# A change to a kernel

A Trainium2 kernel in raw Bass. Each change is traced through the code before it is run; then its result is given, and at the end why.

## The inputs

From the reference program:

~~~python
kernel_name = 'mk_cond_resid_d2_seqx_r4_0cd306'
~~~

The reference program's inputs, by name, type and shape:

~~~text
x: float32 [128, 64, 512]
itok_B_0_7: int32 [128]
fside_8xS_0: float32 [8, 64]
itok_B_0_6: int32 [128]
L0_cond_weights: float32 [8, 64, 64]
L1_cond_W: float32 [512, 512]
L1_cond_A: float32 [8, 16, 512]
L1_cond_Bm: float32 [8, 512, 16]
L1_cond_scalings: float32 [8]
~~~

## The kernel

This version passes the check below.

~~~python
from contextlib import ExitStack
import concourse.bass as bass
from concourse import mybir
F32 = mybir.dt.float32
F32R = mybir.dt.float32r
BF16 = mybir.dt.bfloat16
I32 = mybir.dt.int32
ALU = mybir.AluOpType
ACT = mybir.ActivationFunctionType
AX_X = mybir.AxisListType.X
ds = bass.ds
def cond_residual_layers(nc, x, subject, bias, adapter, w, W, A, Bm, scal, out):
    B, C, T = x.shape
    S = w.shape[0]
    K, R, _ = A.shape
    P = 128
    TC = T // P
    G = 4
    GR = G * R
    assert 2 * C == P and T % P == 0 and T * 4 == 2048 and GR <= 64 and K == S == 8
    PAIRS = B // 2
    MIXED = K // 2
    XR = 4
    OR = 4
    AHEAD = 6
    HELD = 4
    W_BATCH, W_AHEAD, W_SUBJECT, W_PLACE = 0, 2, 4, 6
    HEAD = 4
    BODY = 8
    BODIES = 6
    TAIL = HEAD + BODY * BODIES
    assert PAIRS == 64 and BODIES == K - 2 and TAIL % 4 == 0 and TAIL <= PAIRS - MIXED
    with ExitStack() as ctx:
        def sb(name, shape, dt=F32):
            return ctx.enter_context(nc.sbuf_tensor(name, shape, dt))
        def sem(name):
            return ctx.enter_context(nc.semaphore(name))
        m_hi = sb("m_hi", [P, K * TC * T], F32R)
        m_lo = sb("m_lo", [P, K * TC * T], F32R)
        wt = sb("wt", [P, TC, T])
        b_parts = sb("b_parts", [P, T], F32R)
        a_f = sb("a_f", [GR, T])
        a_parts = sb("a_parts", [P, T], F32R)
        b_nat = sb("b_nat", [P, K, TC * R])
        b_dup = sb("b_dup", [P, TC, P // R, R])
        x_ring = sb("x_ring", [P, XR, T])
        o_ring = sb("o_ring", [P, OR, T])
        w_nat = o_ring
        p_all = sb("p_all", [P, S, C])
        bias_all = sb("bias_all", [P, S, C])
        p_pair = sb("p_pair", [P, XR, C])
        bias_pair = sb("bias_pair", [P, XR, P])
        x1 = sb("x1", [P, 2, TC, P])
        x1_hi = sb("x1_hi", [P, HELD, TC, P], F32R)
        x1_lo = sb("x1_lo", [P, HELD, TC, P], F32R)
        m_f = sb("m_f", [P, 2, T])
        ident = sb("ident", [P, P])
        before = sb("before", [P, P])
        ones = sb("ones", [P, P])
        before_b = sb("before_b", [P, P], BF16)
        ones_b = sb("ones_b", [P, P], BF16)
        ident_b = sb("ident_b", [P, P], BF16)
        ident_halves = sb("ident_halves", [P, C])
        scal_all = sb("scal_all", [P, K])
        neg = sb("neg", [P, 2])
        iota_i = sb("iota_i", [P, B], I32)
        iota = sb("iota", [P, B])
        pid_i = sb("pid_i", [P, 1], I32)
        ids_i = sb("ids_i", [P, 2], I32)
        ids = sb("ids", [P, 2])
        vals = sb("vals", [P, 3], BF16)
        onehot = sb("onehot", [P, K], BF16)
        cnt_i = sb("cnt_i", [P, 2, K], I32)
        even_odd = sb("even_odd", [P, 2, K])
        key = sb("key", [P, K])
        prec = sb("prec", [P, K, K])
        prec_n = sb("prec_n", [P, 2, K, K])
        at_place = sb("at_place", [P, K, K])
        start = sb("start", [P, 2, K])
        last = sb("last", [P, K])
        quant = sb("quant", [P, 3, K])
        quant_b = sb("quant_b", [P, 3])
        small = sb("small", [P, 2])
        place = sb("place", [P, B], BF16)
        table = sb("table", [1, PAIRS * 8], I32)
        order = sb("order", [1, K], I32)
        order_f = sb("order_f", [1, K])
        ps = ctx.enter_context(nc.psum_tensor("ps", [P, 8, 512], F32))
        b_turned_at = ps[:, 4, :].rearrange("p (c n) -> p n c", c=TC)
        def l0_banks(u):
            return 6 * (u % 2)
        ids_in = sem("ids_in")
        subject_in = sem("subject_in")
        w_in = [sem(f"w_in{c}") for c in range(TC)]
        w0_in = sem("w0_in")
        bias_in = sem("bias_in")
        bnat_in = sem("bnat_in")
        scal_in = sem("scal_in")
        consts = sem("consts")
        consts_b = sem("consts_b")
        p_ready = sem("p_ready")
        dve_step = sem("dve_step")
        oh_ready = sem("oh_ready")
        counted = sem("counted")
        place_ready = sem("place_ready")
        batches_tabled = sem("batches_tabled")
        others_tabled = sem("others_tabled")
        order_ready = sem("order_ready")
        batches_ready = sem("batches_ready")
        others_ready = sem("others_ready")
        wt_turned = sem("wt_turned")
        wt_copied = sem("wt_copied")
        b_nat_ready = sem("b_nat_ready")
        b_dupped = sem("b_dupped")
        b_turned = sem("b_turned")
        b_rounded = sem("b_rounded")
        b_ready = sem("b_ready")
        warmed = sem("warmed")
        a_in = sem("a_in")
        a_rounded = sem("a_rounded")
        a_ready = sem("a_ready")
        m_summed = sem("m_summed")
        m_added = sem("m_added")
        m_hi_ready = sem("m_hi_ready")
        m_ready = sem("m_ready")
        x_in = [sem(f"x_in{i}") for i in range(XR)]
        pair_ready = sem("pair_ready")
        l0_done = sem("l0_done")
        x1_ready = sem("x1_ready")
        x1_hi_ready = sem("x1_hi_ready")
        x1_lo_ready = sem("x1_lo_ready")
        l1_done = sem("l1_done")
        out_ready = sem("out_ready")
        out_odd_ready = sem("out_odd_ready")
        even_out = [sem(f"even_out{i}") for i in range(OR)]
        odd_out = [sem(f"odd_out{i}") for i in range(OR)]
        def at_least(eng, s, v):
            if not isinstance(v, int) or v > 0:
                eng.wait_ge(s, v)
        def pairs(eng, step, head=HEAD):
            for j in range(head):
                step(j, j, None)
            with eng.Fori(0, BODIES) as n:
                for u in range(BODY):
                    step(n * BODY + (head + u), (head + u) % 8, n)
            for j in range(head + BODY * BODIES, PAIRS):
                step(j, j % 8, None)
        def tiles_of(j, u, n):
            if n is not None:
                return {5: [(n + 2, 0)], 7: [(n + 2, 1)], 1: [(n + 2, 2)], 3: [(n + 2, 3)]}.get(u, [])
            return {1: [(1, 0)], 2: [(1, 1)], 3: [(1, 2), (1, 3)]}.get(j, [])
        def split_at(j, u, n):
            if n is not None:
                return {4: [(n + 1, 3)], 6: [(n + 2, 0)], 0: [(n + 2, 1)], 2: [(n + 2, 2)]}.get(u, [])
            return {2: [(1, 0)], 3: [(1, 1)], TAIL: [(K - 1, 3)]}.get(j, [])
        def makes_parts(j, u, n):
            if n is None:
                return 1 if j == 0 else None
            return n + 2 if u == HEAD else None
        def n_of_mixed(j):
            return j - (PAIRS - MIXED) if isinstance(j, int) and j >= PAIRS - MIXED else None
        def words(eng, regs, where, most):
            eng.load(regs, where)
            return [eng.snap(r, min_val=0, max_val=most) for r in regs]
        def after(j, u, each):
            return j * (each // XR) + (each - each // XR * (u % XR))
        block = ctx.enter_context(nc.Block())
        @block.sync
        def _(sp):
            with nc.allow_non_contiguous_dma(reason="indices, one per partition"):
                sp.dma_start(ids_i[:, 0:1], adapter.rearrange("(b a) -> b a", a=1)).then_inc(ids_in, 16)
            sp.dma_start(b_nat[:], Bm.rearrange("k (p c) r -> p k (c r)", c=TC)).then_inc(bnat_in, 16)
            for half in range(2):
                sp.dma_start(p_all[C * half:C * half + C], w.rearrange("s c d -> c s d")).then_inc(w0_in, 16)
            def load_w(c):
                cols = slice(c * P, c * P + P)
                sp.dma_start(w_nat[:, :, cols], W[:, cols].rearrange("(o p) t -> p o t", p=P)).then_inc(w_in[c], 16)
            load_w(0)
            load_w(1)
            regs = [sp.alloc_register(f"sp_word{i}") for i in range(4)]
            def load_a(i):
                k, = words(sp, regs[:1], order[0:1, ds(i, 1)], K - 1)
                at_least(sp, a_ready, i)
                sp.dma_start(a_f[:], A[ds(k, 1)].to_broadcast([G, R, T])).then_inc(a_in, 16)
            def load_x(j, slot, b):
                at_least(sp, l0_done, j - XR + 1)
                for half in range(2):
                    sp.dma_start(x_ring[C * half:C * half + C, slot, :], x[ds(b[half], 1)]
                                 .rearrange("b c t -> (b c) t")).then_inc(x_in[slot], 16)
            sp.wait_ge(order_ready, 1)
            load_a(0)
            load_w(2)
            sp.dma_start(bias_all[:], bias.rearrange("s d -> (s d)").rearrange("(a n) -> a n", a=1)
                         .to_broadcast([P, S * C]).rearrange("p (s d) -> p s d", s=S)).then_inc(bias_in, 16)
            load_w(3)
            sp.wait_ge(batches_ready, 1)
            for j in range(XR):
                load_x(j, j, words(sp, regs[:2], table[0:1, j * 8:j * 8 + 2], B - 1))
            load_a(1)
            for j in range(XR, AHEAD):
                load_x(j, j % XR, words(sp, regs[:2], table[0:1, j * 8:j * 8 + 2], B - 1))
            def step(j, u, n):
                if n is not None and u == HEAD - 1:
                    load_a(n + 2)
                more = not isinstance(j, int) or j + AHEAD < PAIRS
                b = words(sp, regs[:4 if more else 1], table[0:1, ds(j * 8, 4 if more else 1)], B - 1)
                if more:
                    load_x(j + AHEAD, (u + AHEAD) % XR, b[W_AHEAD:W_AHEAD + 2])
                sp.wait_ge(out_ready, j + 1)
                sp.dma_start(out[ds(b[0], 1)].rearrange("b c t -> (b c) t"),
                             o_ring[0:C, u % OR, :]).then_inc(even_out[u % OR], 16)
            pairs(sp, step, HEAD - 1)
            for slot in range(OR):
                sp.wait_ge(even_out[slot], 16 * (PAIRS // OR))
                sp.wait_ge(odd_out[slot], 16 * (PAIRS // OR))
        @block.gpsimd
        def _(pool):
            nc.gpsimd.iota(iota_i[:], [[1, B]], base=0, channel_multiplier=0).then_inc(consts, 1)
            nc.gpsimd.iota(pid_i[:], [[0, 1]], base=0, channel_multiplier=1).then_inc(consts, 1)
            nc.gpsimd.memset(ones[:], 1.0).then_inc(consts, 1)
            nc.gpsimd.memset(ident[:], 0.0).then_inc(consts, 1)
            pool.wait_ge(consts, 4)
            nc.gpsimd.affine_select(out=before[:], in_=ones[:], compare_op=ALU.is_gt, fill=0.0, base=0,
                                    pattern=[[1, P]], channel_multiplier=-1).then_inc(consts, 1)
            nc.gpsimd.affine_select(out=ident[:], in_=ident[:], compare_op=ALU.not_equal, fill=1.0, base=0,
                                    pattern=[[-1, P]], channel_multiplier=1).then_inc(consts, 1)
            nc.gpsimd.memset(neg[:], 0.0).then_inc(consts, 1)
            pool.wait_ge(consts, 7)
            nc.gpsimd.affine_select(out=neg[:, 0:1], in_=neg[:, 0:1], compare_op=ALU.is_gt, fill=-1.0,
                                    base=2 * R, pattern=[[0, 1]], channel_multiplier=-1).then_inc(consts, 1)
            nc.gpsimd.affine_select(out=neg[:, 1:2], in_=neg[:, 1:2], compare_op=ALU.is_gt, fill=-1.0,
                                    base=R, pattern=[[0, 1]], channel_multiplier=-1).then_inc(consts, 1)
            pool.wait_ge(consts, 9)
            nc.gpsimd.affine_select(out=neg[:, 1:2], in_=neg[:, 1:2], compare_op=ALU.is_gt, fill=0.0,
                                    base=2 * R, pattern=[[0, 1]], channel_multiplier=-1).then_inc(consts, 1)
            pool.wait_ge(consts, 10)
            nc.gpsimd.affine_select(out=neg[:, 1:2], in_=neg[:, 1:2], compare_op=ALU.is_gt, fill=-1.0,
                                    base=3 * R, pattern=[[0, 1]], channel_multiplier=-1).then_inc(consts, 1)
            nc.gpsimd.memset(b_dup[:], 0.0).then_inc(consts, 1)
            pool.wait_ge(consts, 12)
            nc.gpsimd.memset(a_parts[GR:P, :].bitcast(F32), 0.0).then_inc(consts, 1)
            pool.wait_ge(consts, 13)
            pool.wait_ge(bnat_in, 16)
            pool.wait_ge(scal_in, 16)
            nc.gpsimd.tensor_tensor(b_nat[:], b_nat[:], scal_all[:].unsqueeze(2).to_broadcast([P, K, TC * R]),
                                    ALU.mult).then_inc(b_nat_ready, 1)
            pool.wait_ge(b_nat_ready, 1)
            regs = [pool.alloc_register(f"pool_word{i}") for i in range(2)]
            def dup_b(i):
                k, = words(pool, regs[:1], order[0:1, ds(i, 1)], K - 1)
                at_least(pool, b_turned, i)
                nc.gpsimd.tensor_copy(b_dup[:, :, 0:G, :], b_nat[:, ds(k, 1), :].rearrange("p k (c r) -> p (k c) r", c=TC)
                                      .unsqueeze(2).to_broadcast([P, TC, G, R])).then_inc(b_dupped, 1)
            pool.wait_ge(order_ready, 1)
            dup_b(0)
            pool.wait_ge(w0_in, 32)
            pool.wait_ge(consts_b, 4)
            nc.gpsimd.tensor_tensor(p_all[:], p_all[:], ident_halves[:].unsqueeze(1).to_broadcast([P, S, C]),
                                    ALU.add).then_inc(p_ready, 1)
            pool.wait_ge(b_dupped, 1)
            pool.wait_ge(p_ready, 1)
            pool.wait_ge(others_ready, 2)
            def step(j, u, n):
                place_at = n + 2 if n is not None and u == HEAD else 1 if n is None and j == 1 else None
                if place_at is not None:
                    dup_b(place_at)
                    pool.wait_ge(b_dupped, place_at + 1)
                slot = u % XR
                at_least(pool, x1_ready, j - XR + 1)
                s = words(pool, regs, table[0:1, ds(j * 8 + W_SUBJECT, 2)], S - 1)
                def place_p(half):
                    rows = slice(C * half, C * half + C)
                    nc.gpsimd.tensor_copy(p_pair[rows, slot, :], p_all[rows, ds(s[half], 1), :]
                                          .rearrange("p s d -> p (s d)")).then_inc(pair_ready, 1)
                at_least(pool, pair_ready, j * 4)
                place_p(1)
                pool.wait_ge(pair_ready, j * 4 + 1)
                place_p(0)
                if isinstance(j, int) and j == 0:
                    pool.wait_ge(bias_in, 16)
                for half in range(2):
                    nc.gpsimd.tensor_copy(bias_pair[:, slot, C * half:C * half + C], bias_all[:, ds(s[half], 1), :]
                                          .rearrange("p s d -> p (s d)")).then_inc(pair_ready, 1)
            pairs(pool, step)
        @block.vector
        def _(dve):
            steps = [0]
            def did(ins):
                steps[0] += 1
                ins.then_inc(dve_step, 1)
                return steps[0]
            def need(number):
                dve.wait_ge(dve_step, number)
            def tt(o, a, b, op):
                return did(nc.vector.tensor_tensor(o, a, b, op))
            counts, earlier = ps[:, 0, 0:K], ps[:, 0, K:2 * K]
            over_k = [P, K, K]
            dve.wait_ge(consts, 2)
            iota_done = did(nc.vector.tensor_copy(iota[:], iota_i[:]))
            dve.wait_ge(consts, 6)
            nc.vector.tensor_copy(ones_b[:], ones[:]).then_inc(consts_b, 1)
            nc.vector.tensor_copy(before_b[:], before[:]).then_inc(consts_b, 1)
            nc.vector.tensor_copy(ident_b[:], ident[:]).then_inc(consts_b, 1)
            nc.vector.tensor_tensor(ident_halves[:], ident[:, 0:C], ident[:, C:2 * C], ALU.add).then_inc(consts_b, 1)
            dve.wait_ge(ids_in, 16)
            need(did(nc.vector.tensor_copy(ids[:, 0:1], ids_i[:, 0:1])))
            nc.vector.tensor_scalar(onehot[:], iota[:, 0:K], ids[:, 0:1], None, ALU.is_equal).then_inc(oh_ready, 1)
            dve.wait_ge(counted, 1)
            key_done = did(nc.vector.scalar_tensor_tensor(out=key[:], in0=counts, scalar=float(K), in1=iota[:, 0:K],
                                                          op0=ALU.mult, op1=ALU.subtract))
            cnt_done = did(nc.vector.tensor_copy(cnt_i[:, 0], counts))
            need(key_done)
            prec_done = tt(prec[:], key[:].unsqueeze(1).to_broadcast(over_k), key[:].unsqueeze(2).to_broadcast(over_k),
                           ALU.is_gt)
            need(cnt_done)
            odd_done = did(nc.vector.tensor_scalar(cnt_i[:, 1], cnt_i[:, 0], 1, None, ALU.bitwise_and))
            need(prec_done)
            place_of_done = did(nc.vector.tensor_reduce(quant[:, 1, :], prec[:], AX_X, ALU.add))
            need(odd_done)
            did(nc.vector.tensor_copy(even_odd[:, 1], cnt_i[:, 1]))
            even_done = tt(even_odd[:, 0], counts, cnt_i[:, 1], ALU.subtract)
            need(place_of_done)
            at_done = tt(at_place[:], quant[:, 1, :].unsqueeze(1).to_broadcast(over_k),
                         iota[:, 0:K].unsqueeze(2).to_broadcast(over_k), ALU.is_equal)
            need(even_done)
            prec_n_done = [tt(prec_n[:, h], prec[:], even_odd[:, h].unsqueeze(1).to_broadcast(over_k), ALU.mult)
                           for h in range(2)][-1]
            need(at_done)
            at_done = tt(at_place[:], at_place[:], iota[:, 0:K].unsqueeze(1).to_broadcast(over_k), ALU.mult)
            need(prec_n_done)
            start_done = did(nc.vector.tensor_reduce(start[:].rearrange("p h k -> p (h k)"),
                                                     prec_n[:].rearrange("p h k m -> p (h k) m"), AX_X, ALU.add))
            need(at_done)
            order_done = did(nc.vector.tensor_reduce(order_f[:], at_place[0:1], AX_X, ALU.add))
            need(start_done)
            tt(quant[:, 0, :], start[:, 0], earlier, ALU.add)
            left_done = tt(start[:, 1], start[:, 1], start[:, 0], ALU.subtract)
            need(order_done)
            nc.vector.tensor_copy(order[:], order_f[:]).then_inc(order_ready, 1)
            whole_done = did(nc.vector.tensor_reduce(small[:, 0:1], even_odd[:, 0], AX_X, ALU.add))
            last_done = tt(last[:], even_odd[:, 0], earlier, ALU.is_equal)
            did(nc.vector.tensor_copy(vals[:, 0:1], pid_i[:]))
            need(whole_done)
            need(did(nc.vector.scalar_tensor_tensor(out=start[:, 1], in0=start[:, 1], scalar=small[:, 0:1],
                                                    in1=even_odd[:, 0], op0=ALU.add, op1=ALU.subtract)))
            need(tt(quant[:, 2, :], last[:], start[:, 1], ALU.mult))
            need(tt(quant[:], quant[:], onehot[:].unsqueeze(1).to_broadcast([P, 3, K]), ALU.mult))
            dve.wait_ge(subject_in, 16)
            did(nc.vector.tensor_copy(vals[:, 1:2], ids_i[:, 1:2]))
            need(did(nc.vector.tensor_reduce(quant_b[:], quant[:], AX_X, ALU.add)))
            did(nc.vector.tensor_copy(vals[:, 2:3], quant_b[:, 1:2]))
            nc.vector.tensor_scalar(place[:], iota[:], quant_b[:, 2:3], quant_b[:, 0:1],
                                    ALU.subtract, ALU.is_equal).then_inc(place_ready, 1)
            dve.wait_ge(batches_tabled, 1)
            rows_of = table[:].rearrange("a (j e) -> a j e", e=8)
            batches = ps[0:1, 1, 0:B].rearrange("a (j h) -> a j h", h=2)
            did(nc.vector.tensor_copy(rows_of[:, :, W_BATCH:W_BATCH + 2], batches))
            need(did(nc.vector.tensor_copy(rows_of[:, 0:PAIRS - AHEAD, W_AHEAD:W_AHEAD + 2], batches[:, AHEAD:, :])))
            nc.vector.memset(small[:, 1:2], 0.0).then_inc(batches_ready, 1)
            def a_split(i):
                dve.wait_ge(a_rounded, i + 1)
                nc.vector.scalar_tensor_tensor(out=a_parts[0:GR, :], in0=a_parts[0:GR, :], scalar=neg[0:GR, 0:1], in1=a_f[:],
                                               op0=ALU.mult, op1=ALU.add).then_inc(a_ready, 1)
            def b_split(i):
                dve.wait_ge(b_rounded, i + 1)
                nc.vector.scalar_tensor_tensor(out=b_parts[:], in0=b_parts[:], scalar=neg[:, 1:2], in1=b_turned_at,
                                               op0=ALU.mult, op1=ALU.add).then_inc(b_ready, 1)
            def m_add(t, chunk):
                dve.wait_ge(m_summed, t + 1)
                if isinstance(t, int) and t < TC:
                    dve.wait_ge(wt_copied, t + 1)
                at_least(dve, m_ready, t - 1)
                nc.vector.tensor_tensor(m_f[:, chunk % 2], ps[:, 4 + chunk % 2, :], wt[:, chunk, :],
                                        ALU.add).then_inc(m_added, 1)
            def m_split(t, chunk):
                dve.wait_ge(m_hi_ready, t + 1)
                cols = ds(t * T, T) if not isinstance(t, int) else slice(t * T, t * T + T)
                nc.vector.tensor_tensor(m_lo[:, cols], m_f[:, chunk % 2], m_hi[:, cols], ALU.subtract).then_inc(m_ready, 1)
            def x1_add(j, u):
                dve.wait_ge(l0_done, j + 1)
                at_least(dve, x1_lo_ready, j - 1)
                bank = l0_banks(u)
                nc.vector.tensor_tensor(x1[:, u % 2].rearrange("p c (h d) -> p c h d", h=2),
                                        ps[:, bank:bank + 2, 0:TC * C].rearrange("p h (c d) -> p c h d", c=TC),
                                        bias_pair[:, u % XR, :].rearrange("p (h d) -> p h d", h=2).unsqueeze(1)
                                        .to_broadcast([P, TC, 2, C]), ALU.add).then_inc(x1_ready, 1)
            def x1_split(j, u):
                dve.wait_ge(x1_hi_ready, j + 1)
                nc.vector.tensor_tensor(x1_lo[:, u % HELD], x1[:, u % 2], x1_hi[:, u % HELD],
                                        ALU.subtract).then_inc(x1_lo_ready, 1)
            dve.wait_ge(consts, 13)
            b_split(0)
            a_split(0)
            m_add(0, 0)
            m_add(1, 1)
            m_split(0, 0)
            x1_add(0, 0)
            m_add(2, 2)
            x1_split(0, 0)
            m_split(1, 1)
            m_add(3, 3)
            m_split(2, 2)
            m_split(3, 3)
            x1_add(1, 1)
            x1_split(1, 1)
            def step(j, u, n):
                if not isinstance(j, int) or j + 2 < PAIRS:
                    x1_add(j + 2, u + 2)
                    x1_split(j + 2, u + 2)
                for place_at, chunk in split_at(j, u, n):
                    m_split(place_at * TC + chunk, chunk)
                if makes_parts(j, u, n) is not None:
                    a_split(makes_parts(j, u, n))
                    b_split(makes_parts(j, u, n))
                for place_at, chunk in tiles_of(j, u, n):
                    m_add(place_at * TC + chunk, chunk)
                if n is None and j == HEAD - 1:
                    m_split(TC + 2, 2)
            pairs(dve, step)
        @block.scalar
        def _(act):
            act.dma_start(scal_all[:], scal.rearrange("(a k) -> a k", a=1).to_broadcast([P, K])).then_inc(scal_in, 16)
            with nc.allow_non_contiguous_dma(reason="indices, one per partition"):
                act.dma_start(ids_i[:, 1:2], subject.rearrange("(b a) -> b a", a=1)).then_inc(subject_in, 16)
            regs = [act.alloc_register(f"act_word{i}") for i in range(3)]
            act.wait_ge(consts, 3)
            nc.scalar.activation(x1[:, 0, 0, 0:1], ones[:, 0:1], ACT.Copy).then_inc(warmed, 1)
            def a_round(i):
                act.wait_ge(a_in, 16 + i * 16)
                at_least(act, m_summed, i * TC)
                nc.scalar.activation(a_parts[0:GR, :], a_f[:], ACT.Copy).then_inc(a_rounded, 1)
            def b_round(i):
                act.wait_ge(b_turned, i + 1)
                at_least(act, m_summed, i * TC)
                nc.scalar.activation(b_parts[:], b_turned_at, ACT.Copy).then_inc(b_rounded, 1)
            def m_round(t, chunk):
                act.wait_ge(m_added, t + 1)
                cols = ds(t * T, T) if not isinstance(t, int) else slice(t * T, t * T + T)
                nc.scalar.activation(m_hi[:, cols], m_f[:, chunk % 2], ACT.Copy).then_inc(m_hi_ready, 1)
            def x1_round(j, u):
                act.wait_ge(x1_ready, j + 1)
                at_least(act, l1_done, j - HELD + 1)
                nc.scalar.activation(x1_hi[:, u % HELD], x1[:, u % 2], ACT.Copy).then_inc(x1_hi_ready, 1)
            def copy_out(j, u, places):
                at_least(act, even_out[u % OR], after(j - OR, u, 16))
                at_least(act, odd_out[u % OR], after(j - OR, u, 16))
                act.wait_ge(l1_done, j + 1)
                if places is None:
                    nc.scalar.activation(o_ring[:, u % OR, :], ps[:, 2 + u % 2, :], ACT.Copy).then_inc(out_ready, 1)
                    return
                nc.scalar.activation(o_ring[0:C, u % OR, :], ps[0:C, 2 + u % 2, :], ACT.Copy).then_inc(out_ready, 1)
                with act.If_ne(regs[1], regs[2]):
                    nc.scalar.activation(o_ring[C:2 * C, u % OR, :], ps[C:2 * C, 4 + u % 2, :],
                                         ACT.Copy).then_inc(out_odd_ready, 1)
                with act.Else():
                    nc.scalar.activation(o_ring[C:2 * C, u % OR, :], ps[C:2 * C, 2 + u % 2, :],
                                         ACT.Copy).then_inc(out_odd_ready, 1)
            def store_odd(j, u, b):
                if n_of_mixed(j) is None:
                    act.wait_ge(out_ready, j + 1)
                else:
                    act.wait_ge(out_odd_ready, n_of_mixed(j) + 1)
                act.dma_start(out[ds(b, 1)].rearrange("b c t -> (b c) t"),
                              o_ring[C:2 * C, u % OR, :]).then_inc(odd_out[u % OR], 16)
            def copy_wt(c):
                act.wait_ge(wt_turned, c + 1)
                nc.scalar.activation(wt[:, c, :], ps[:, 2 + c % 2, :], ACT.Copy).then_inc(wt_copied, 1)
            act.wait_ge(others_tabled, 1)
            rows_of = table[:].rearrange("a (j e) -> a j e", e=8)
            nc.scalar.activation(rows_of[:, :, W_SUBJECT:W_SUBJECT + 2], ps[0:1, 7, B:2 * B]
                                 .rearrange("a (j h) -> a j h", h=2), ACT.Copy).then_inc(others_ready, 1)
            nc.scalar.activation(rows_of[:, :, W_PLACE:W_PLACE + 2], ps[0:1, 7, 2 * B:3 * B]
                                 .rearrange("a (j h) -> a j h", h=2), ACT.Copy).then_inc(others_ready, 1)
            b_round(0)
            a_round(0)
            copy_wt(0)
            copy_wt(1)
            m_round(0, 0)
            copy_wt(2)
            m_round(1, 1)
            copy_wt(3)
            act.wait_ge(warmed, 1)
            x1_round(0, 0)
            m_round(2, 2)
            m_round(3, 3)
            x1_round(1, 1)
            act.wait_ge(batches_ready, 1)
            def step(j, u, n):
                if not isinstance(j, int) or j + 2 < PAIRS:
                    x1_round(j + 2, u + 2)
                if makes_parts(j, u, n) is not None:
                    a_round(makes_parts(j, u, n))
                    b_round(makes_parts(j, u, n))
                b, = words(act, regs[:1], table[0:1, ds(j * 8 + (W_BATCH + 1), 1)], B - 1)
                places = None
                if n_of_mixed(j) is not None:
                    places = words(act, regs[1:3], table[0:1, ds(j * 8 + W_PLACE, 2)], K - 1)
                copy_out(j, u, places)
                for place_at, chunk in tiles_of(j, u, n):
                    m_round(place_at * TC + chunk, chunk)
                store_odd(j, u, b)
            pairs(act, step)
        @block.tensor
        def _(pe):
            pe.wait_ge(consts_b, 3)
            pe.wait_ge(oh_ready, 1)
            nc.tensor.matmul(ps[:, 0, 0:K], ones_b[:], onehot[:], start=True, stop=True)
            nc.tensor.matmul(ps[:, 0, K:2 * K], before_b[:], onehot[:], start=True, stop=True).then_inc(counted, 1)
            def turn_w(c):
                pe.wait_ge(w_in[c], 16)
                at_least(pe, wt_copied, c - 1)
                for o in range(TC):
                    nc.tensor.matmul(ps[:, 2 + c % 2, o * P:o * P + P], w_nat[:, o, c * P:c * P + P], ident[:],
                                     is_transpose=True, start=o == 0, stop=False)
                nc.tensor.matmul(ps[:, 2 + c % 2, c * P:c * P + P], ident_b[:], ident_b[:],
                                 start=False, stop=True).then_inc(wt_turned, 1)
            def turn_b(i):
                pe.wait_ge(b_dupped, i + 1)
                at_least(pe, m_added, i * TC - 1)
                for c in range(TC):
                    mm = nc.tensor.transpose(ps[:, 4, c * P:c * P + P],
                                             b_dup[:, c].rearrange("p g r -> p (g r)"), ident[:])
                mm.then_inc(b_turned, 1)
            pe.wait_ge(place_ready, 1)
            nc.tensor.matmul(ps[0:1, 1, 0:B], vals[:, 0:1], place[:], start=True, stop=True).then_inc(batches_tabled, 1)
            for m in range(1, 3):
                mm = nc.tensor.matmul(ps[0:1, 7, m * B:(m + 1) * B], vals[:, m:m + 1], place[:],
                                      start=True, stop=True)
            mm.then_inc(others_tabled, 1)
            turn_b(0)
            turn_w(0)
            turn_w(1)
            def m_product(t, chunk):
                at_least(pe, m_added, t - 1)
                nc.tensor.matmul(ps[:, 4 + chunk % 2, :], a_parts[:, chunk * P:chunk * P + P], b_parts[:],
                                 start=True, stop=True).then_inc(m_summed, 1)
            def layer0_inputs(j, u):
                slot = u % XR
                pe.wait_ge(x_in[slot], after(j, u, 32))
                pe.wait_ge(pair_ready, j * 4 + 4)
                at_least(pe, x1_ready, j - 1)
            def layer0(j, u):
                slot = u % XR
                bank = l0_banks(u)
                for c in range(TC):
                    for side in range(2):
                        for half in range(2):
                            rows = slice(C * half, C * half + C)
                            at = c * P + side * C
                            mm = nc.tensor.matmul(ps[side * C:side * C + C, bank + half, c * C:c * C + C],
                                                  x_ring[rows, slot, at:at + C], p_pair[rows, slot, :],
                                                  start=True, stop=True)
                mm.then_inc(l0_done, 1)
            def layer1(j, u, k, bank, done=l1_done, tiles_awaited=False):
                pe.wait_ge(x1_lo_ready, j + 1)
                at_least(pe, out_ready, j - 1)
                if n_of_mixed(j) is not None:
                    at_least(pe, out_odd_ready, n_of_mixed(j) - 1)
                for c in range(TC):
                    if tiles_awaited:
                        pe.wait_ge(m_ready, c + 1)
                    for part, m in ((x1_hi, m_hi), (x1_hi, m_lo), (x1_lo, m_hi)):
                        mm = nc.tensor.matmul(ps[:, bank, :], part[:, u % HELD, c, :],
                                              m[:, ds(k * (TC * T) + c * T, T)],
                                              start=(c == 0 and part is x1_hi and m is m_hi),
                                              stop=(c == TC - 1 and part is x1_lo))
                if done is not None:
                    mm.then_inc(done, 1)
            pe.wait_ge(a_ready, 1)
            pe.wait_ge(b_ready, 1)
            m_product(0, 0)
            m_product(1, 1)
            turn_w(2)
            layer0_inputs(0, 0)
            layer0(0, 0)
            turn_w(3)
            m_product(2, 2)
            m_product(3, 3)
            pe.wait_ge(others_ready, 2)
            layer0_inputs(1, 1)
            layer0(1, 1)
            regs = [pe.alloc_register(f"pe_word{i}") for i in range(2)]
            def step(j, u, n):
                mixed = n_of_mixed(j) is not None
                if u % 2 == 0 and (not isinstance(j, int) or j + 2 < PAIRS):
                    layer0_inputs(j + 2, u + 2)
                    layer0_inputs(j + 3, u + 3)
                k = words(pe, regs[:2 if mixed else 1], table[0:1, ds(j * 8 + W_PLACE, 2 if mixed else 1)], K - 1)
                if u % 2 == 0 and (not isinstance(j, int) or j + 2 < PAIRS):
                    layer0(j + 2, u + 2)
                    layer0(j + 3, u + 3)
                if makes_parts(j, u, n) is not None:
                    turn_b(makes_parts(j, u, n))
                if n is not None and u == HEAD + 1:
                    pe.wait_ge(m_ready, n * TC + 2 * TC)
                if n is None and j == TAIL + 1:
                    pe.wait_ge(m_ready, K * TC)
                if mixed:
                    with pe.If_ne(regs[0], regs[1]):
                        layer1(j, u, k[1], 4 + u % 2, done=None)
                layer1(j, u, k[0], 2 + u % 2, tiles_awaited=n is None and j == 0)
                for place_at, chunk in tiles_of(j, u, n):
                    pe.wait_ge(a_ready, place_at + 1)
                    pe.wait_ge(b_ready, place_at + 1)
                    m_product(place_at * TC + chunk, chunk)
            pairs(pe, step)
_INS = ['x', 'itok_B_0_7', 'fside_8xS_0', 'itok_B_0_6', 'L0_cond_weights', 'L1_cond_W', 'L1_cond_A', 'L1_cond_Bm',
        'L1_cond_scalings']
_OUTS = [((128, 64, 512), 'float32')]
def kernel(**inputs):
    import numpy as _np
    import concourse.bacc as _bacc
    from concourse import mybir as _mybir
    from concourse.bass_utils import run_bass_kernel_spmd as _run
    nc = _bacc.Bacc("TRN2", target_bir_lowering=False, num_devices=1)
    arrays, args = {}, []
    for name in _INS:
        a = _np.ascontiguousarray(inputs[name])
        arrays[f"in_{name}_dram"] = a
        args.append(nc.dram_tensor(f"in_{name}_dram", a.shape, _mybir.dt.from_np(a.dtype), kind="ExternalInput").ap())
    for i, (shape, dtype) in enumerate(_OUTS):
        dt = _mybir.dt.from_np(_np.dtype(dtype))
        args.append(nc.dram_tensor(f"out_{i}_dram", shape, dt, kind="ExternalOutput").ap())
    cond_residual_layers(nc, *args)
    r = _run(nc, [arrays], core_ids=[0])
    return r.results[0]["out_0_dram"]
~~~

## The check

Each version is built for the chip and then run in the instruction-level simulator with its race detector on. The run must end, and the outputs must be finite and agree with the reference within bounds. A version can fail by a data race, a semaphore race, a deadlock, NaN or inf, wrong values, a read of memory that it has not written, or a refusal by the build. The simulator fills memory that was never written with NaN and refuses most reads of bytes that still belong to an earlier tile. The race detector takes semaphore waits and drains, with what follows from them, as order. Queue order serves between TensorE's matmuls and transposes, except in the row-tile case below; on another engine it does not order a compute instruction's write after an earlier compute instruction's read, whatever the distance. It also counts as data races, when nothing orders them, two engines on one PSUM bank and 32-partition quadrant, reads included; two matmuls from different row tiles of one tiling mode into one bank and quadrant; and two Pool instructions in which different Q7 cores both read or both write the same 16 partitions, the cores being counted from each operand's start partition. A wait on an engine's compute instruction covers its earlier compute instructions. Most reads of SBUF or PSUM bytes last written under another tensor's name are refused, padding included.

## Change 1, to the kernel above

~~~diff
--- before.py
+++ after.py
@@ -22,7 +22,8 @@
     MIXED = K // 2
     XR = 4
     OR = 4
-    AHEAD = 6
+    AHEAD = 7
+    L0_QUAD = 4
     HELD = 4
     W_BATCH, W_AHEAD, W_SUBJECT, W_PLACE = 0, 2, 4, 6
     HEAD = 4
@@ -87,8 +88,9 @@
         order_f = sb("order_f", [1, K])
         ps = ctx.enter_context(nc.psum_tensor("ps", [P, 8, 512], F32))
         b_turned_at = ps[:, 4, :].rearrange("p (c n) -> p n c", c=TC)
-        def l0_banks(u):
-            return 6 * (u % 2)
+        def l0_out(u):
+            cols = TC * C * (u // 2 % 2)
+            return ps[:, 6 * (u % 2):6 * (u % 2) + 2, cols:cols + TC * C]
         ids_in = sem("ids_in")
         subject_in = sem("subject_in")
         w_in = [sem(f"w_in{c}") for c in range(TC)]
@@ -379,9 +381,8 @@
             def x1_add(j, u):
                 dve.wait_ge(l0_done, j + 1)
                 at_least(dve, x1_lo_ready, j - 1)
-                bank = l0_banks(u)
                 nc.vector.tensor_tensor(x1[:, u % 2].rearrange("p c (h d) -> p c h d", h=2),
-                                        ps[:, bank:bank + 2, 0:TC * C].rearrange("p h (c d) -> p c h d", c=TC),
+                                        l0_out(u).rearrange("p h (c d) -> p c h d", c=TC),
                                         bias_pair[:, u % XR, :].rearrange("p (h d) -> p h d", h=2).unsqueeze(1)
                                         .to_broadcast([P, TC, 2, C]), ALU.add).then_inc(x1_ready, 1)
             def x1_split(j, u):
@@ -538,19 +539,25 @@
                 slot = u % XR
                 pe.wait_ge(x_in[slot], after(j, u, 32))
                 pe.wait_ge(pair_ready, j * 4 + 4)
-                at_least(pe, x1_ready, j - 1)
+                at_least(pe, x1_ready, j - L0_QUAD + 1)
             def layer0(j, u):
                 slot = u % XR
-                bank = l0_banks(u)
+                x1_t = l0_out(u)
                 for c in range(TC):
                     for side in range(2):
                         for half in range(2):
                             rows = slice(C * half, C * half + C)
                             at = c * P + side * C
-                            mm = nc.tensor.matmul(ps[side * C:side * C + C, bank + half, c * C:c * C + C],
+                            mm = nc.tensor.matmul(x1_t[side * C:side * C + C, half, c * C:c * C + C],
                                                   x_ring[rows, slot, at:at + C], p_pair[rows, slot, :],
                                                   start=True, stop=True)
                 mm.then_inc(l0_done, 1)
+            def l0_at(j, u):
+                if isinstance(j, int) and j == 0:
+                    return range(2, L0_QUAD)
+                if u % L0_QUAD == 2 and (not isinstance(j, int) or j + 2 < PAIRS):
+                    return range(2, 2 + L0_QUAD)
+                return ()
             def layer1(j, u, k, bank, done=l1_done, tiles_awaited=False):
                 pe.wait_ge(x1_lo_ready, j + 1)
                 at_least(pe, out_ready, j - 1)
@@ -582,13 +589,12 @@
             regs = [pe.alloc_register(f"pe_word{i}") for i in range(2)]
             def step(j, u, n):
                 mixed = n_of_mixed(j) is not None
-                if u % 2 == 0 and (not isinstance(j, int) or j + 2 < PAIRS):
-                    layer0_inputs(j + 2, u + 2)
-                    layer0_inputs(j + 3, u + 3)
+                l0_pairs = l0_at(j, u)
+                for i in l0_pairs:
+                    layer0_inputs(j + i, u + i)
                 k = words(pe, regs[:2 if mixed else 1], table[0:1, ds(j * 8 + W_PLACE, 2 if mixed else 1)], K - 1)
-                if u % 2 == 0 and (not isinstance(j, int) or j + 2 < PAIRS):
-                    layer0(j + 2, u + 2)
-                    layer0(j + 3, u + 3)
+                for i in l0_pairs:
+                    layer0(j + i, u + i)
                 if makes_parts(j, u, n) is not None:
                     turn_b(makes_parts(j, u, n))
                 if n is not None and u == HEAD + 1:
~~~

### Trace

1. The hunks, in order.
- `AHEAD` 6 → 7: touches the `load_x` prologue, the in-loop `load_x(j + AHEAD, ...)`, `x_in`, `l0_done` and the `W_AHEAD` table copy. `L0_QUAD = 4` is new.
- `l0_banks` → `l0_out(u)`: banks 0–1 (even u) or 6–7 (odd u), columns 0:256 or 256:512 by `u // 2 % 2`.
- `x1_add` on VectorE reads `l0_out(u)`.
- `layer0_inputs`: the `x1_ready` wait goes from `j - 1` to `j - 3`.
- `layer0` writes `x1_t[side*C:..., half, c*C:...]`.
- `l0_at` and the PE `step`: layer 0 runs for pairs 2, 3 at step 0, then four pairs at each step with `u % 4 == 2`.

2. `l0_out` addresses. `TC * C` = 256 fp32, so two pairs fill one 512-column bank exactly.
- Pair 0: banks 0–1, cols 0:256. Pair 1: banks 6–7, cols 0:256.
- Pair 2: banks 0–1, cols 256:512. Pair 3: banks 6–7, cols 256:512. Pair 4 equals pair 0.
- Pairs j and j+2 now use different columns of the same two banks, on all 128 partitions.
- Every matmul has `start=True, stop=True`, and no group accumulates in these banks, so the cleared written-bits harm nothing.
- The operands are legal: the PE output is 64 fp32 columns inside one bank, and VectorE has one PSUM input.

3. `l0_at` coverage. Pairs 0 and 1 run before the loop. Step 0 gives pairs 2, 3. Step 2 gives 4–7, step 6 gives 8–11. In the loop `u = (4 + u) % 8`, so `u % 4 == j % 4`. Step 58 gives 60–63, and step 62 fails `j + 2 < PAIRS`. Each pair runs once and in order, so `l0_done` still counts pairs. The column half depends on u mod 4, and u+i agrees with the pair index mod 4 on both engines. Writer and reader address the same bytes.

4. `AHEAD = 7` on SyncE. The prologue loads pairs 0–3, then `load_a(1)`, then pairs 4, 5, 6.
- `load_x(6)` waits `l0_done >= 3`, which PE reaches in step 0 with pair 2, before `layer1(0)`.
- Step j loads pair j+7 into slot `(u + 7) % 4` after `l0_done >= j + 4`, meaning pair j+3, the previous user of that slot, is done.
- The last load is at j = 56, pair 63. The table copy fills rows 0:57 from `batches[:, 7:, :]`, 57 rows each, and rows 57 on are read for one word only.
- `sp` uses head 3, so its loop covers j = 3..50, and `more` is true there.
- `x_in[slot]` gets 32 per pair. `after(j, u, 32)` for pair 6 is 48 + (32 − 16) = 64, the second use of slot 2. The count agrees.

5. Can the new grouping deadlock? PE step 2 needs the inputs of pairs 4–7.
- x of pair 7 is loaded at SP step 0 after `l0_done >= 4`, met in PE step 0.
- `pair_ready >= 32` needs Pool step 7, which waits `x1_ready >= 4`. That is `x1_add(3)` in DVE step 1, which needs `l0_done >= 4` and `x1_lo_ready >= 2`. It comes before any `m_add` of that step. DVE step 0 has `a_split(1)` and `b_split(1)`; `b_turned >= 2` comes from PE step 0.
- `turn_b(1)` needs `b_dupped >= 2` from Pool step 1, which precedes Pool steps 2, 3 that PE step 0 already needed.
- PE step 6 needs pair 11: SP step 4 waits `l0_done >= 8` (PE step 2), and SP step 3 waits `out_ready >= 4`, which needs `layer1(3)`. Pool step 11 needs `x1_ready >= 8`, from DVE step 5. All of these come from PE steps up to 5.
- Pool step 12 runs `dup_b(3)` after `b_turned >= 3` (PE step 4) and reads `x1_ready >= 9`; PE needs it at step 10.
No cycle turns up on these trips, and the waits can all be met.

6. The relaxed wait, on the same bytes. Pair j overwrites the columns of pair j−4. `at_least(pe, x1_ready, j - 3)` means `x1_add(j-4)` has completed. For pair 4 it waits for 1, which is `x1_add(0)`. The byte-level write after read is closed by that line.

7. The same wait, by bank. The Trainium skill, page "PSUM — Partial Sum Buffer", states that two engines on one bank and quadrant collide even at disjoint columns, and that PSUM must be guarded by bank and quadrant, not by address. The check counts this as a race. Is the PE write of pair j ordered against the VectorE read of pair j−2?
- Step 0, pair 2 (banks 0–1) against `x1_add(0)`: the wait value is −1 and is skipped. However PE waited `m_added >= 2` in `m_product(3, 3)`, and `m_add(1, 1)` precedes `x1_add(0, 0)`, so that does not cover it. `pair_ready >= 12` and `>= 16` come from Pool steps 2, 3, whose `x1_ready` waits are −1 and 0, both skipped. `x_in` for pairs 2, 3 waits on nothing from `l0_done`. `others_ready` is ScalarE's early work. So `layer0(2)` writes banks 0–1 with nothing ordering it after `x1_add(0)`, and `x1_add(0)` waits only `l0_done >= 1`.
- Pair 3 (banks 6–7) against `x1_add(1)`: the wait value is 0 and is skipped, where the old code waited for 2. `x1_add(1)` waits `l0_done >= 2` only. This pair is unordered as well.

8. Middle trips. At step 2 all four `layer0_inputs` come first, the largest being `x1_ready >= 4`, so the reads of pairs 0–3 are covered. Then `layer0(4)`, (5), (6), (7) issue back to back with no wait between them.
- `x1_add(4)` waits `l0_done >= 5` and `x1_lo_ready >= 3`, then reads banks 0–1, cols 0:256.
- `layer0(6)` writes banks 0–1, cols 256:512, with no wait on `x1_ready >= 5`.
- Neither access is ordered after the other. The same holds for 60/62 and 61/63 on the last trip.
The conflict repeats in every group of four.

9. Other neighbours. ScalarE's table reads of bank 7 are ordered before pair 3's columns by `pe.wait_ge(others_ready, 2)`. VectorE's early reads of banks 0 and 1 precede `b_split(0)`, and PE waits `b_ready >= 1`. The two row tiles (`half` 0, 1) still write different banks. No SBUF is added.

10. Weighing. Indices, counts and space hold, and no deadlock was traced. The fault is a PE write and a VectorE read on one bank and quadrant with no semaphore between them. It is structural and does not depend on the schedule. It should be met first at PE step 0, `layer0(2)` against `x1_add(0)` on banks 0–1, and again within every group of four. The forecast is a data race from a PSUM bank conflict.

Verdict before the run: it fails with a data race (chance of passing: 4 in 100).

### Result

The version failed with a data race.

~~~text
PsumBankConflict: PSUM bank conflict (core 0): PE WRITE(ps) and the earlier DVE READ(ps) both use PSUM bank 0, partitions 0-31, and nothing orders them: the earlier instruction is DVE instruction #42 and engine PE is only synchronized with DVE instructions through #40.
Prior Instruction I-1846 : DVE TensorTensor wait:S[l0_done]>=1 out=[dt.float32@x1_set:[[1024, 128], [1, 512]]] in=[dt.float32@ps_set:[[4096, 128], [64, 4], [512, 2], [1, 64]], dt.float32@bias_pair_set:[[512, 128], [0, 4], [1, 128]]] op=AluOpType.add  update:S[x1_ready]++1
Current Instruction I-2853 :  PE Matmult out=[dt.float32@ps_set+256:[[4096, 64], [1, 64]]] in=[dt.float32@p_pair_set+128:[[256, 64], [1, 64]], dt.float32@x_ring_set+1024:[[2048, 64], [1, 64]]] start_tensor_calc=True stop_tensor_calc=True tile_size=(64, 64) tile_position=(0, 0) 
~~~

## Trying a fix

Step 7 found this: DVE I-1846 (`wait:S[l0_done]>=1`) is `x1_add(0)`, and PE I-2853 (`ps_set+256`, bank 0) is `layer0(2)`. Step 8's pairs share the fault. Reading only after the second pair on those banks keeps each group of four whole.

~~~diff
--- before.py
+++ after.py
@@ -380,5 +380,5 @@
                 nc.vector.tensor_tensor(m_lo[:, cols], m_f[:, chunk % 2], m_hi[:, cols], ALU.subtract).then_inc(m_ready, 1)
             def x1_add(j, u):
-                dve.wait_ge(l0_done, j + 1)
+                dve.wait_ge(l0_done, j + (3 if u % L0_QUAD < 2 else 1))
                 at_least(dve, x1_lo_ready, j - 1)
                 nc.vector.tensor_tensor(x1[:, u % 2].rearrange("p c (h d) -> p c h d", h=2),
~~~

`x1_add(0)` now waits for `layer0(2)`, and `x1_add(1)` for `layer0(3)`; later groups repeat this. The next group's writes still follow all four reads, through its largest `x1_ready` wait. The new risk is deadlock, but PE reaches pairs 2 and 3 with `m_added >= 2`, met before `x1_add(0)`, and later groups take all inputs first. The largest count is 64, for pair 61. A hidden fault is the remaining doubt. Chance of passing: 90 in 100.

The patched version passed the check.

The pass confirms that delaying the VectorE reads of the first two pairs in each group leaves no conflict and no deadlock; the patched version was not run on a chip. It cures the fault and keeps `AHEAD = 7`, the column halves and the groups of four. It gives up the overlap of `x1_add` for each of a group's first two pairs with `layer0` of the two pairs after it.

## Why change 1 failed

The check, and the Trainium skill's page "PSUM — Partial Sum Buffer", require ordering between two engines on one bank and quadrant whatever the columns. Before the change, `at_least(pe, x1_ready, j - 1)` and groups of two pairs on separate banks supplied it. By that page a chip is harmed when the accesses overlap in time: status 1004 and wrong reads (not run).

The trace in hindsight. Step 7 decided it, by applying the rule per bank and quadrant and finding that PE's waits stop short of `x1_add(0)`. Step 8's conflict was not reached in the failing run; the code supports it, and the patched wait orders those pairs as well. The failing run, which stopped at PE step 0, did not settle step 5's finding of no deadlock. The patched version ran to its end with the same groups and a stricter VectorE wait, which supports it.

To carry over. When a change packs several results into different columns of one PSUM bank and relaxes the writer's wait to match the columns, check each engine's access against every other engine's access to that bank and quadrant, reads included. Include the first trips, where the wait value drops to zero or below and is skipped.
